# A change to a kernel

A Trainium2 kernel in raw Bass. Each change is traced through the code before it is run; then its result is given, and at the end why.

## The inputs

From the reference program:

~~~python
kernel_name = 'mk_decoder_preln_d2_seqx_r8_7674d2'
~~~

The reference program's inputs, by name, type and shape:

~~~text
x: float32 [16, 64, 256]
ctx_2048: float32 [16, 64, 256]
pos_BxS2: int32 [16, 64]
itok_BxS_4096_4607: int32 [16, 64]
mask_BxS2_ik0: int32 [16, 64]
L0_attn_Wqkv_w: float32 [768, 256]
L0_attn_Wqkv_b: float32 [768]
L0_attn_out_w: float32 [256, 256]
L0_attn_out_b: float32 [256]
L0_xattn_Wq: float32 [256, 256]
L0_xattn_bq: float32 [256]
L0_xattn_Wk: float32 [256, 256]
L0_xattn_bk: float32 [256]
L0_xattn_Wv: float32 [256, 256]
L0_xattn_bv: float32 [256]
L0_xattn_Wo: float32 [256, 256]
L0_xattn_bo: float32 [256]
L0_xattn_ln_gamma: float32 [256]
L0_xattn_ln_beta: float32 [256]
L0_xattn_residual_scale: float32 []
L0_ffn_norm_w: float32 [256]
L0_ffn_gate_w: float32 [32, 256]
L0_ffn_w13: float32 [32, 256, 256]
L0_ffn_w2: float32 [32, 128, 256]
L0_ffn_shared_gate_w: float32 [256, 128]
L0_ffn_shared_up_w: float32 [256, 128]
L0_ffn_shared_down_w: float32 [128, 256]
L1_attn_w_qkv: float32 [768, 256]
L1_attn_w_o: float32 [256, 256]
L1_xattn_Wq: float32 [2048, 256]
L1_xattn_Wk: float32 [512, 256]
L1_xattn_Wv: float32 [512, 256]
L1_xattn_Wo: float32 [256, 2048]
L1_xattn_q_norm_w: float32 [128]
L1_xattn_k_norm_w: float32 [128]
L1_ffn_gate_w: float32 [64, 256]
L1_ffn_gu_w: float32 [64, 128, 256]
L1_ffn_dp_w: float32 [64, 256, 64]
L1_ffn_sh_gate_w: float32 [64, 256]
L1_ffn_sh_up_w: float32 [64, 256]
L1_ffn_sh_down_w: float32 [256, 64]
L1_ffn_sh_gate1_w: float32 [1, 256]
~~~

## The kernel

This version passes the check below. Parts that the changes do not touch are left out, as marked.

~~~python
import numpy as np
import concourse.bass as bass
from concourse import mybir
from contextlib import ExitStack
F32 = mybir.dt.float32
F16 = mybir.dt.float16
BF16 = mybir.dt.bfloat16
I32 = mybir.dt.int32
U32 = mybir.dt.uint32
ALU = mybir.AluOpType
ACT = mybir.ActivationFunctionType
AX = mybir.AxisListType
P = 128
B, S, D = 16, 64, 256
NT = B * S // P
DC = D // P
H = 16
HD = D // H
HG = P // HD
QH = 64 // HD
NP = H // 2
# ... lines 22 to 25 left out
class Store:
# ... lines 27 to 30 left out
    def sb(self, name, shape, dt=F32):
        return self.stack.enter_context(self.nc.sbuf_tensor(name, shape, dt))
# ... lines 33 to 41 left out
    def sems(self, prefix, names):
        return [self.sem(f"{prefix}_{n}") for n in names.split()]
# ... lines 44 to 60 left out
def there(n, count=NT):
    return type(n) is not int or 0 <= n < count
def attention16(nc, C, tag, kind, w, ahead=None, slots=None, split=None):
    cross, causal, biased = kind == "cross", kind == "causal", kind == "self"
    x, ident, hmask, neghalf, ctxT = C["x"], C["ident"], C["hmask"], C["neghalf"], C["ctxT"]
    m = Store(nc)
    with m.stack:
        sb, ps = m.sb, m.ps
# ... lines 69 to 90 left out
        else:
            mx = sb(f"{tag}mx", [P, H])
            nb = sb(f"{tag}nb", [P, H])
# ... lines 94 to 96 left out
        p_s = ps(f"{tag}ps", [P, 2, 512])
        p_t = ps(f"{tag}pt", [P, 2, 512])
# ... lines 99 to 107 left out
        (var_ok, rstd_ok, hn_ok, turned, hT_ok, qk_ok, q_out, k_out, v_ok, v_out, s_ok, s_out,
         exp_ok, pt_ok, pt_out, o_ok, o_out, ct_ok, ct_out, proj_ok, zeroed, dve_step, max_ok,
         dvar_ok, drstd_ok, r_step, l_step, res_ok, pool_step, ready, xb_ok) = m.sems(
# ... lines 111 to 120 left out
        def _(pool):
            pool.memset(V2[:, :, :, :, :], 0.0).then_inc(zeroed, 1)
            pool.wait_ge(zeroed, 1)
            for par in range(2):
                col = par * (HD + 1) + HD
                pool.memset(V2[64 * par:64 * par + 64, :, :, :, col:col + 1], 1.0).then_inc(zeroed, 1)
# ... lines 127 to 182 left out
        def _(act):
            def h_out(n):
                act.wait_ge(turned, n + 1)
                act.activation(hT[:, n % 2, :, :], p_h, ACT.Copy).then_inc(hT_ok, 1)
            def q_copy(n):
                u = n % 2
                act.wait_ge(qk_ok, n + 1)
                if causal:
                    act.activation(qT[:, u, :, :], p_qg, ACT.Copy).then_inc(q_out, 1)
                else:
                    for g in range(DC):
                        ins = act.activation(qT[:, u, g, :], p_qg[:, g, :], ACT.Identity, bias=(bk if cross else bq)[:, g:g + 1])
                    ins.then_inc(q_out, 1)
            def exps(n):
                u = n % 2
                act.wait_ge(s_out, n + 1)
                if cross:
                    act.activation(sc[:, u, :, :], sc[:, u, :, :], ACT.Exp, scale=QSCALE).then_inc(exp_ok, 1)
                    return
                for h in range(H):
                    ins = act.activation(sc[:, u, h, :], p_sc[:, h, :], ACT.Exp, bias=nb[:, h:h + 1], scale=QSCALE)
                ins.then_inc(exp_ok, 1)
            def pt_copy(n):
                act.wait_ge(pt_ok, n + 1)
                act.activation(PT[:, n % 2, :, :], p_tp, ACT.Copy).then_inc(pt_out, 1)
            def ct_copy(n):
                act.wait_ge(ct_ok, n + 1)
                act.activation(cT[:, n % 2, :, :], p_o[:, 0:D].rearrange("p (c t) -> p c t", c=DC), ACT.Copy).then_inc(ct_out, 1)
# ... lines 211 to 222 left out
            for n in range(NT):
                exps(n)
# ... lines 225 to 237 left out
        def _(pe):
            def turn(n):
# ... lines 240 to 242 left out
                for c in range(DC):
                    ins = pe.transpose(p_h[:, c, :], hn[:, n % 2, P * c:P * c + P], ident[:, :])
# ... lines 245 to 259 left out
            def scores(n):
# ... lines 261 to 263 left out
                if n >= 1:
                    pe.wait_ge(s_out if cross else exp_ok, n)
                if causal:
                    for r in range(2):
                        pe.matmul(p_s[:, r, :], ident16[:, :], cmask16[:, :, :].rearrange("p h k -> p (h k)"),
                                  start=True, stop=False, skip_group_check=True)
                for g in range(DC):
                    for b in range(2):
                        ts = slice(S * b, S * b + S)
                        if not cross:
                            for r in range(2):
                                rows = slice(64 * r, 64 * r + 64)
                                ins = pe.matmul(p_s[S * b:S * b + S, r, 256 * g:256 * g + 256], qT[rows, u, g, ts],
                                                KB[rows, g, :, ts], start=not causal, stop=True, skip_group_check=causal)
                        else:
                            for par in range(2):
                                for r in range(2):
                                    rows = slice(64 * r, 64 * r + 64)
                                    ins = pe.matmul(p_st[S * par:S * par + S, r, 2 * g:2 * g + 2, ts],
                                                    qT[rows, u, g, ts], KB[rows, g, par:QH:2, ts], start=True, stop=True)
                ins.then_inc(s_ok, 1)
            def turn_probs(n):
                pe.wait_ge(exp_ok, n + 1)
                for j in range(NP):
                    ins = pe.transpose(p_tp[:, j, :], sc[:, n % 2, 2 * j:2 * j + 2, :].rearrange("p a k -> p (a k)"), ident[:, :])
                ins.then_inc(pt_ok, 1)
            def pv(n):
                u = n % 2
                pe.wait_ge(exp_ok if cross else pt_out, n + 1)
# ... lines 293 to 295 left out
                E = sc[:, u, :, :].rearrange("p (a c) k -> p a (c k)", c=2)
                for j in range(NP):
                    pr = pair_of(j)
                    for b in range(2):
                        lhs = (E if cross else PT[:, u, :, :])[:, j, S * b:S * b + S]
                        ins = pe.matmul(p_o[S * b:S * b + S, OW * pr:OW * pr + OW], lhs, V2[:, u, pr, b, :], start=True, stop=True)
                ins.then_inc(o_ok, 1)
            def turn_ctx(n):
                pe.wait_ge(o_out, n + 1)
                for c in range(DC):
                    ins = pe.transpose(p_o[:, P * c:P * c + P], cn[:, n % 2, P * c:P * c + P], ident[:, :])
                ins.then_inc(ct_ok, 1)
            def project(n):
# ... lines 309 to 311 left out
                ins.then_inc(proj_ok, 1)
# ... lines 313 to 340 left out
        def _(dve):
# ... lines 342 to 363 left out
            def v_copy(n):
                u = n % 2
                dve.wait_ge(v_ok, n + 1)
                for b in range(2):
                    for par in range(2):
                        src = p_v[S * b:S * b + S, 0:D].rearrange("p (n a d) -> p n a d", a=2, d=HD)[:, :, par, :]
                        dst_ = V2[64 * par:64 * par + 64, u, :, b, par * (HD + 1):par * (HD + 1) + HD]
                        if causal:
                            ins = dve.tensor_copy(dst_, src)
                        else:
                            bias = bv[S * b:S * b + S, :].rearrange("p (n a d) -> p n a d", a=2, d=HD)[:, :, par, :]
                            ins = dve.tensor_tensor(dst_, src, bias, ALU.add)
                ins.then_inc(v_out, 1)
            def soft(n):
                u = n % 2
                dve.wait_ge(s_ok, n + 1)
                if cross:
                    E = sc[:, u, :, :].rearrange("p (r a c) k -> p r a (c k)", r=2, c=2)
                    for b in range(2):
                        ts = slice(S * b, S * b + S)
                        ins = dve.tensor_scalar(E[:, :, :, ts], p_st[:, :, :, ts], -50.0 / QSCALE, C["hi"][:, 2 * n + b:2 * n + b + 1],
# ... lines 385 to 387 left out
                dve.tensor_reduce(mx[:, :], p_sc, AX.X, ALU.max).then_inc(max_ok, 1)
                dve.wait_ge(max_ok, n + 1)
                dve.tensor_scalar(nb[:, :], mx[:, :], -QSCALE, None, ALU.mult).then_inc(s_out, 1)
            def o_norm(n):
                u, sums = n % 2, O[:, :, HD]
                dve.wait_ge(o_ok, n + 1)
# ... lines 394 to 405 left out
                dve.tensor_tensor(cn[:, u, :].rearrange("p (h d) -> p h d", d=HD), O[:, :, 0:HD], bcast(rs[:, 0, :], 2, HD),
                                  ALU.mult).then_inc(o_out, 1)
            def residual(n):
                u, proj = n % 2, p_o[:, D:2 * D]
                dve.wait_ge(proj_ok, n + 1)
# ... lines 411 to 426 left out
            if causal:
                dve.tensor_copy(ident16[:, :], ident[:, :])
# ... lines 429 to 459 left out
XH, KVH, XD = 16, 4, 128
XSCALE = float(1.0 / np.sqrt(np.float32(XD)))
RH = XD // 2
KEYS = 2 * S
# ... lines 464 to 470 left out
class Split:
    COLS = DC * (XH + 2 * KVH) * XD
    def __init__(self, g, loaded):
        self.raw = g.sb("xraw", [P, self.COLS])
        self.parts = g.sb("xparts", [P, 2, self.COLS], F16)
        self.loaded, self.high_ok, self.low_ok = loaded, g.sem("xw_high_ok"), g.sem("xw_low_ok")
    def share(self, n):
        return bass.ds(n * (self.COLS // NT), self.COLS // NT)
    def high(self, act, n):
        if type(n) is int and n == 0:
            act.wait_ge(self.loaded, 64)
        act.activation(self.parts[:, 0, self.share(n)], self.raw[:, self.share(n)], ACT.Copy, scale=W_UP)
        act.activation(self.raw[:, self.share(n)], self.raw[:, self.share(n)], ACT.Copy, scale=W_UP).then_inc(self.high_ok, 1)
    def low(self, pool, n):
        pool.wait_ge(self.high_ok, n + 1)
# ... lines 486 to 553 left out
def attention128(nc, C, w):
    x, ident, neghalf, ctxT = C["x"], C["ident"], C["neghalf"], C["ctxT"]
    tc, ts = C["rope"].tab_c, C["rope"].tab_s
    m = Store(nc)
    NSQ = XH + 2 * KVH
    with m.stack:
        sb, ps = m.sb, m.ps
# ... lines 561 to 569 left out
        sv = sb("xsv", [P, NSQ])
        sr = sb("xsr", [P, NSQ])
        V = sb("xV", [P, 2, 2, KVH, XD])
        QT = sb("xQT", [P, 2, XH, S])
        KT = sb("xKT", [P, 2 * KVH, KEYS])
        hs = sb("xhs", [P, 2, 2, DC, P], F16)
# ... lines 576 to 581 stand in the diff
        OT = sb("xOT", [P, XH, 2, S])
        p_r = [ps(f"xpr{i}", [P, 4, XD]) for i in range(2)]
        p_t = [ps(f"xpt{i}", [P, 4, P]) for i in range(2)]
# ... lines 585 to 603 stand in the diff
            def root(n, u):
                pool.wait_ge(var_ok, n + 1)
                pool.tensor_tensor(mv[:, u, 3:4], mv[:, u, 2:3], neghalf[:, 0:1], ALU.pow).then_inc(rstd_ok, 1)
            def add(n, k):
                pool.wait_ge(rope_ok, n * 6 + k + 1)
                blk = qr[:, 4 * k:4 * k + 4, :]
                pool.tensor_tensor(blk, blk, t2[:, k % 2, :, :], ALU.add).then_inc(add_ok, 1)
            def rms_root(n, part):
                pool.wait_ge(ms_ok, n * 2 + part + 1)
                c = RMS[part]
                pool.tensor_tensor(sr[:, c], sv[:, c], neghalf[:, 0:1].to_broadcast([P, c.stop - c.start]), ALU.pow).then_inc(sr_ok, 1)
            def step(n1, u1):
# ... lines 616 to 619 left out
                if type(n1) is not int or 1 <= n1 < NT - 1:
                    root(n1 + 1, 1 - u1)
# ... lines 622 to 633 left out
        def _(act):
            def turned(j, dst, src):
                act.wait_ge(t_ok, j + 1)
                act.activation(dst, src, ACT.Copy).then_inc(t_out, 1)
            def own(t):
                return t.rearrange("p c (b k) -> p c b k", b=2)
            def h_out(n, u, j, bank):
                act.wait_ge(t_ok, j + 1)
# ... lines 642 to 647 stand in the diff
                    turned(j, dst.rearrange("p b h q -> p h b q"), p_t[bank][:, :, :].rearrange("p h (b q) -> p h b q", b=2))
                else:
                    turned(j, KT[:, 4 * (i - 4):4 * (i - 4) + 4, :], p_t[bank][:, :, :])
            def square(n, k):
                act.wait_ge(r_ok, n * 8 + k + 1)
                act.activation(sq[:, SQI[k] % 2, :, :], p_r[k % 2][:, :, :], ACT.Square).then_inc(sq_ok, 1)
# ... lines 654 to 664 stand in the diff
                turned(j, PT[:, k % 2, :, :], p_t[bank][:, :, :])
            def o_copy(n, u, k):
                act.wait_ge(o_ok, n * 4 + k + 1)
                act.activation(OT[:, 8 * (k % 2):8 * (k % 2) + 8, k // 2, :],
                               p_o[(u + k) % 2][:, :].rearrange("p (h q) -> p h q", q=S), ACT.Copy).then_inc(o_out, 1)
            def early(n, u):
                h_out(0, 0, 0, 0)
                for k in (0, 1, 2, 3, 4):
                    square(0, k)
                    if k == 1:
                        h_out(1, 1, 1, 1)
                v_copy(0, 0, 5)
                square(0, 6)
                v_copy(0, 0, 7)
# ... lines 679 to 684 stand in the diff
                qk_out(base + T_K[0], 4, bank(T_K[0]))
# ... lines 686 to 703 stand in the diff
                pt_copy(n, 3, base + T_P[3], bank(T_P[3]))
# ... lines 705 to 728 stand in the diff
                o_copy(n, u, 3)
            skewed(act, early, mixed, late)
        @block.tensor
        def _(pe):
            def turn_h(n, u, j, bank):
# ... lines 734 to 740 stand in the diff
                pe.wait_ge(*freed[k])
                i = 0
                for c in range(DC):
                    for sw, sx in PASSES:
                        if k < 4:
                            lhs, rhs = hs[:, u, sx, c, :], wq[:, sw, c, 512 * k:512 * k + 512]
# ... lines 747 to 751 left out
            def scores(n, k):
                b, half = k // 2, k % 2
                pe.wait_ge(exp_ok, n * 4 + max(k - 1, 0))
                for i in range(4):
                    h = 8 * half + 2 * i
                    ins = pe.matmul(p_s[k % 2][:, i, :], QT[:, b, h:h + 2, :].rearrange("p h q -> p (h q)"),
                                    KT[:, KVH * b + h // 4, :], start=True, stop=True)
                ins.then_inc(s_ok, 1)
            def turn_probs(n, k, j, bank):
                pe.wait_ge(e_ok, n * 4 + k + 1)
                pe.wait_ge(t_out, j - 1)
                for i in range(4):
                    ins = pe.transpose(p_t[bank][:, i, :], E[:, 4 * k + i, :], ident[:, :])
                ins.then_inc(t_ok, 1)
            def pv(n, u, k, j):
                pe.wait_ge(t_out, j + 1)
                if k == 1:
                    pe.wait_ge(x_ok, n)
                else:
                    pe.wait_ge(o_out, n * 4 + max(k - 1, 0))
# ... lines 772 to 776 left out
                ins.then_inc(o_ok, 1)
            def project(n, u, quarter):
                if quarter == 0:
                    pe.wait_ge(o_out, n * 4 + 4)
                for h in range(4 * quarter, 4 * quarter + 4):
                    ins = pe.matmul(p_o[u][:, 0:D], OT[:, h, :, :].rearrange("p b q -> p (b q)"), wo[:, h, :],
                                    start=(h == 0), stop=(h == XH - 1))
# ... lines 784 to 806 stand in the diff
                    if there(n - 1):
                        project(n - 1, 1 - u, quarter)
                pe.wait_ge(t_out, base - 1)
                fill(n1, u1, 0)
                turn_qk(n, 4, base + T_K[0], bank(T_K[0]))
                project_before(0)
                fill(n1, u1, 1)
                turn_qk(n, 5, base + T_K[1], bank(T_K[1]))
                project_before(1)
                pe.wait_ge(t_out, base + 2)
                scores(n, 0)
                fill(n1, u1, 2)
                scores(n, 1)
                project_before(2)
                fill(n1, u1, 3)
                project_before(3)
                pe.wait_ge(ctx_ok, n1 + 1)
                fill(n1, u1, 4)
                turn_probs(n, 0, base + T_P[0], bank(T_P[0]))
                fill(n1, u1, 5)
# ... lines 827 to 830 left out
                scores(n, 3)
                fill(n1, u1, 6)
                turn_probs(n, 2, base + T_P[2], bank(T_P[2]))
                turn_qk(n1, 0, base + T_Q[0], bank(T_Q[0]))
                fill(n1, u1, 7)
                turn_probs(n, 3, base + T_P[3], bank(T_P[3]))
# ... lines 837 to 847 stand in the diff
                turn_qk(n, 5, base + 1, bank(1))
                for quarter in range(4):
                    project(n - 1, 1 - u, quarter)
                pe.wait_ge(t_out, base + 2)
                scores(n, 0)
                scores(n, 1)
# ... lines 854 to 867 left out
        def _(dve):
# ... lines 869 to 879 left out
            def low(n, u, bank):
                own = lambda t: t.rearrange("p c (b k) -> p c b k", b=2)
                dve.wait_ge(high_ok, n + 1)
                dve.scalar_tensor_tensor(hs[:, u, 1, :, :], p_t[bank][:, 0:DC, :], H_UP, hs[:, u, 0, :, :], ALU.mult, ALU.subtract)
                dve.scalar_tensor_tensor(kv[:, u, 1, :, :, S:KEYS], own(p_t[bank][:, 0:DC, :]), H_UP, kv[:, u, 0, :, :, S:KEYS],
                                         ALU.mult, ALU.subtract).then_inc(t_out, 1)
                dve.wait_ge(chigh_ok, n + 1)
                dve.scalar_tensor_tensor(kv[:, u, 1, :, :, 0:S], own(ctxT[:, :, bass.ds(n * P, P)]), H_UP, kv[:, u, 0, :, :, 0:S],
                                         ALU.mult, ALU.subtract).then_inc(ctx_ok, 1)
            def rope(n, i):
# ... lines 890 to 893 left out
                if type(n) is not int or n * 6 + i > 1:
                    dve.wait_ge(add_ok, n * 6 + i - 1)
# ... lines 896 to 898 left out
                dve.tensor_tensor(blk, src[:, :, :], bcast(cosw, 1, 4), ALU.mult)
                for half in range(2):
                    mine, other = slice(RH * half, RH * half + RH), slice(RH * (1 - half), RH * (1 - half) + RH)
                    ins = dve.tensor_tensor(t2[:, i % 2, :, mine], src[:, :, other], bcast(sinw[:, mine], 1, 4), ALU.mult)
                ins.then_inc(rope_ok, 1)
            def mean_square(n, part):
# ... lines 905 to 920 stand in the diff
                dve.reciprocal(rc[:, c], sm[:, c]).then_inc(rc_ok, 1)
                dve.wait_ge(rc_ok, n * 4 + k + 1)
                dve.tensor_tensor(E[:, c, :], E[:, c, :], bcast(rc[:, c], 2, KEYS), ALU.mult).then_inc(e_ok, 1)
            def residual(n, u):
                dve.wait_ge(proj_ok, n + 1)
                dve.tensor_tensor(tile_of(n), tile_of(n), p_o[u][:, 0:D], ALU.add).then_inc(x_ok, 1)
            dve.wait_ge(C["rope"].made, 8)
            def early(n, u):
# ... lines 929 to 932 left out
                norm_b(1, 1)
                for i in range(4):
                    rope(0, i)
                    if i == 0:
                        low(1, 1, 1)
                mean_square(0, 0)
# ... lines 939 to 952 stand in the diff
                normalise(n, 1)
                if there(n - 1):
                    residual(n - 1, 1 - u)
# ... lines 956 to 983 stand in the diff
            skewed(dve, early, mixed, late)
SQI = {0: 0, 1: 1, 2: 2, 3: 3, 4: 4, 6: 5}
RING = (0, 1, 2, 3, 4, 6)
RMS = (slice(0, XH), slice(XH, XH + 2 * KVH))
E1, K1, I1 = 64, 8, 64
NPAIR = E1 // 2 + 1
WROWS = 2 * NPAIR
CH = 512
NCH = B * S // CH
def moe_dense(nc, C, a, out):
    x, ident, neghalf = C["x"], C["ident"], C["neghalf"]
    m = Store(nc)
    wt_dram = nc.dram_tensor("wt_dram", [WROWS, B * S], F32, kind="Internal").ap()
    with m.stack:
        hs = m.sb("m1hs", [P, 2, DC, B * S], F16)
# ... lines 999 to 1003 left out
        high_ok, prep_ok = m.sems("m1", "high_ok prep_ok")
        def load_raw(sp, p, u):
            sp.dma_start(raw[:, u, :], a["m1_w"][bass.ds(p, 1), :, :].rearrange("a p n -> p (a n)")).then_inc(w_in[u], 16)
        def low_part(pool, p, u):
            pool.wait_ge(high_ok, p + 1)
            pool.tensor_tensor(ws[:, u, 1, :], raw[:, u, :], ws[:, u, 0, :], ALU.subtract).then_inc(prep_ok, 1)
        def scaled_raw(act, u):
            act.activation(raw[:, u, :], raw[:, u, :], ACT.Copy, scale=W_UP).then_inc(high_ok, 1)
        r = Store(nc)
        with r.stack:
# ... lines 1014 to 1029 left out
            WT = r.sb("m1WT", [WROWS, B * S])
            p_t = [r.ps(f"m1pt{i}", [P, DC, P]) for i in range(2)]
            p_l = [r.ps(f"m1pl{i}", [P, 512]) for i in range(2)]
            p_w = [r.ps(f"m1pw{i}", [P, CH]) for i in range(NCH)]
            (loaded, stat_ok, var_ok, rstd_ok, hn_ok, t_ok, hT_ok, hi_ok, lo_ok, l_ok, lg_ok, top_ok, ex_ok,
             step, W_ok, w_ok, WT_ok, stored) = r.sems(
                "m1", "loaded stat_ok var_ok rstd_ok hn_ok t_ok hT_ok hi_ok lo_ok l_ok lg_ok top_ok ex_ok"
                      " step W_ok w_ok WT_ok stored")
            with nc.Block() as block:
# ... lines 1039 to 1055 left out
                def _(act):
                    def inputs(n, u):
                        act.wait_ge(t_ok, n + 1)
                        act.activation(hT[:, u, :, :], p_t[u][:, :, :], ACT.Copy).then_inc(hT_ok, 1)
                        act.activation(hs[:, 0, :, bass.ds(n * P, P)], p_t[u][:, :, :], ACT.Copy, scale=H_UP).then_inc(hi_ok, 1)
                    def logits(n, u):
                        act.wait_ge(l_ok, n + 1)
                        act.activation(lg[:, bass.ds(n, 1), :].rearrange("p a e -> p (a e)"), p_l[u][:, 0:E1 + 1], ACT.Copy).then_inc(lg_ok, 1)
                    def mixed(n, u, n1, u1):
                        inputs(n1, u1)
# ... lines 1066 to 1068 left out
                    act.activation(sg1[:, :, :], lg[:, :, E1:E1 + 1], ACT.Exp, scale=-1.0).then_inc(ex_ok, 1)
                    act.wait_ge(top_ok, NT + 1)
                    act.activation(ex[:, :, :], df[:, :, :], ACT.Exp).then_inc(ex_ok, 1)
                    for p in range(NR):
                        act.wait_ge(w_in[p], 16)
                        act.activation(ws[:, p, 0, :], raw[:, p, :], ACT.Copy, scale=W_UP)
                        scaled_raw(act, p)
                    for q in range(NCH):
                        act.wait_ge(w_ok, q + 1)
                        act.activation(WT[:, CH * q:CH * q + CH], p_w[q][0:WROWS, :], ACT.Copy).then_inc(WT_ok, 1)
                @block.tensor
                def _(pe):
                    def turn(n, u):
                        pe.wait_ge(hn_ok, n + 1)
                        if type(n) is not int or n >= 2:
                            pe.wait_ge(lo_ok, n - 1)
                        for c in range(DC):
                            ins = pe.transpose(p_t[u][:, c, :], hn[:, u, P * c:P * c + P], ident[:, :])
                        ins.then_inc(t_ok, 1)
                    def route(n, u):
                        pe.wait_ge(hT_ok, n + 1)
                        if type(n) is not int or n >= 1:
# ... lines 1091 to 1095 left out
                    def mixed(n, u, n1, u1):
                        turn(n1, u1)
# ... lines 1098 to 1100 left out
                    for n in range(NT):
                        o = P * n % CH
                        ins = pe.transpose(p_w[P * n // CH][0:WROWS, o:o + P], W[:, n, :], ident[:, :])
# ... lines 1104 to 1106 left out
                def _(dve):
# ... lines 1108 to 1116 left out
                    def norm(n, u):
                        if type(n) is not int or n >= 2:
                            dve.wait_ge(t_ok, n - 1)
# ... lines 1120 to 1122 left out
                    def low(n, u):
                        dve.wait_ge(hi_ok, n + 1)
                        cols = bass.ds(n * P, P)
                        dve.scalar_tensor_tensor(hs[:, 1, :, cols], p_t[u][:, :, :], H_UP, hs[:, 0, :, cols],
                                                 ALU.mult, ALU.subtract).then_inc(lo_ok, 1)
                    def mixed(n, u, n1, u1):
                        norm(n1, u1)
# ... lines 1130 to 1152 left out
        yT = m.sb("m1yT", [P, DC, B * S])
        e = Store(nc)
        with e.stack:
            Wb = e.sb("m1Wb", [P, NR, B * S])
# ... lines 1157 to 1163 left out
            (g_ok, u_ok, silu_ok, sw_ok, act_ok, ah_ok, al_ok, y_ok, yT_ok, turned, x_ok, out_ok) = e.sems(
                "e1", "g_ok u_ok silu_ok sw_ok act_ok ah_ok al_ok y_ok yT_ok turned x_ok out_ok")
# ... lines 1166 to 1176 left out
            def is_pair(p):
                return type(p) is not int or 0 <= p < NPAIR
            with nc.Block() as block:
                @block.sync
                def _(sp):
                    def load_b(p, u):
                        for h in range(2):
                            sp.dma_start(Wb[64 * h:64 * h + 64, u, :],
                                         wt_dram[bass.ds(p * 2 + h, 1), :].to_broadcast([64, B * S])).then_inc(b_in[u], 16)
# ... lines 1186 to 1195 left out
                    for n in range(NT):
                        sp.wait_ge(x_ok, n + 1)
# ... lines 1198 to 1200 left out
                def _(pool):
                    def pair(p, u, r):
                        if is_pair(p + 2) and not (type(p) is int and p == 0):
# ... lines 1204 to 1206 left out
                def _(act):
                    def silu(j, q):
                        act.wait_ge(g_ok, j + 1)
                        act.activation(sg[:, q, :], p_g[q][:, :], ACT.Silu, scale=1.0 / (H_UP * W_UP)).then_inc(silu_ok, 1)
                    def ahigh(j, q):
                        act.wait_ge(act_ok, j + 1)
                        act.activation(ap[:, q, 0, :], ac[:, q, :], ACT.Copy).then_inc(ah_ok, 1)
                    silu(0, 0)
                    def pair(p, u, r):
                        prep = is_pair(p + 2) and not (type(p) is int and p == 0)
                        u2 = (u + 2) % NR
                        ahigh(p * 2, 0)
                        if prep:
                            act.wait_ge(w_in[u2], (r + (u > 0)) * 16 + 16)
                            act.wait_ge(y_ok, p * 2)
                            act.activation(ws[:, u2, 0, :], raw[:, u2, :], ACT.Copy, scale=W_UP)
# ... lines 1223 to 1229 left out
                    for q in range(NCH):
                        act.wait_ge(y_ok, 2 * NPAIR - 1 + q)
                        for c in range(DC):
                            act.activation(yT[:, c, CH * q:CH * q + CH], p_y[c][q][:, :], ACT.Copy, scale=1.0 / W_UP).then_inc(yT_ok, 1)
                @block.tensor
                def _(pe):
                    def hidden(p, u, q):
                        j = p * 2 + q
                        pe.wait_ge(prep_ok, p + 1)
                        if not (type(p) is int and p == 0):
# ... lines 1240 to 1248 left out
                    def down(p, u, q):
                        j = p * 2 + q
                        first, last = (type(p) is int and p == k for k in (0, NPAIR - 1))
# ... lines 1252 to 1266 left out
                    for n in range(NT):
                        pe.wait_ge(yT_ok, DC * (P * n // CH + 1))
                        if n >= 4:
                            pe.wait_ge(x_ok, n - 3)
                        for c in range(DC):
                            ins = pe.transpose(turns_in[n % 4][:, P * c:P * c + P], yT[:, c, P * n:P * n + P], ident[:, :])
                        ins.then_inc(turned, 1)
                @block.vector
                def _(dve):
# ... lines 1276 to 1300 left out
                    for n in range(NT):
                        dve.wait_ge(turned, n + 1)
                        dve.tensor_tensor(x[:, n, :], x[:, n, :], turns_in[n % 4][:, 0:D], ALU.add).then_inc(x_ok, 1)
E0, K0, I0 = 32, 4, 128
CAP = 2 * B * S * K0 // E0
# ... lines 1306 to 1308 left out
class SlotRows:
# ... lines 1310 to 1323 left out
    def weigh(self, act, n, u):
        act.wait_ge(self.fetched[u], (n - u) * 8 * K0 + 16 * K0)
        for k in range(K0):
            w = self.w4[:, bass.ds(n, 1), k:k + 1].rearrange("p a k -> p (a k)")
            ins = act.activation(self.rows[:, u, k, :], self.rows[:, u, k, :], ACT.Copy, scale=w)
# ... lines 1329 to 1341 left out
def moe_slots(nc, C, a, rows):
    x, ident, neghalf = C["x"], C["ident"], C["neghalf"]
# ... lines 1344 to 1346 left out
    with m.stack:
        hs = m.sb("m0hs", [P, 2, DC, B * S], F16)
# ... lines 1349 to 1359 left out
        sin, sh_ok, sl_ok, gh_ok, gl_ok, dh_ok, dl_ok = m.sems("m0", "sin sh_ok sl_ok gh_ok gl_ok dh_ok dl_ok")
        def load_g(sp, k, u):
            if type(k) is not int or k >= 2:
# ... lines 1363 to 1379 left out
        with r.stack:
# ... lines 1381 to 1407 left out
            p_t = [r.ps(f"m0pt{i}", [P, DC, P]) for i in range(2)]
            p_l = [r.ps(f"m0pl{i}", [P, 512]) for i in range(2)]
            p_p = [r.ps(f"m0pp{i}", [P, 512]) for i in range(2)]
            (loaded, const_ok, stat_ok, var_ok, rstd_ok, ms_ok, rr_ok, hn_ok, h2_ok, t_ok, hT_ok, hi_ok, lo_ok,
             l_ok, lg_ok, top_ok, df_ok, ex_ok, step, M_ok, pos_ok, slot_ok) = r.sems(
                "m0", "loaded const_ok stat_ok var_ok rstd_ok ms_ok rr_ok hn_ok h2_ok t_ok hT_ok hi_ok lo_ok"
                      " l_ok lg_ok top_ok df_ok ex_ok step M_ok pos_ok slot_ok")
            with nc.Block() as block:
# ... lines 1416 to 1443 left out
                def _(act):
                    def inputs(n, u):
                        act.wait_ge(t_ok, n + 1)
                        act.activation(hT[:, u, :, :], p_t[u][:, :, :], ACT.Copy).then_inc(hT_ok, 1)
                        act.activation(hs[:, 0, :, bass.ds(n * P, P)], p_t[u][:, :, :], ACT.Copy, scale=H_UP).then_inc(hi_ok, 1)
                    def logits(n, u):
                        act.wait_ge(l_ok, n + 1)
                        act.activation(lg[:, bass.ds(n, 1), :].rearrange("p a e -> p (a e)"), p_l[u][:, 0:E0], ACT.Copy).then_inc(lg_ok, 1)
                    def high(w, raw, done):
                        act.activation(w, raw, ACT.Copy, scale=W_UP)
                        act.activation(raw, raw, ACT.Copy, scale=W_UP).then_inc(done, 1)
                    for g in range(2):
# ... lines 1456 to 1469 left out
                        act.activation(ex[:, HT * g:HT * g + HT, :], df[:, HT * g:HT * g + HT, :], ACT.Exp).then_inc(ex_ok, 1)
                @block.tensor
                def _(pe):
                    def turn(n, u):
# ... lines 1474 to 1478 left out
                        ins.then_inc(t_ok, 1)
# ... lines 1480 to 1590 left out
        with e.stack:
# ... lines 1592 to 1603 left out
            p_s = [e.ps(f"m0ps{i}", [P, CH]) for i in range(2)]
            xin = [e.sem(f"e0_xin{u}") for u in range(2)]
            stored = [e.sem(f"e0_stored{u}") for u in range(2)]
            (su_ok, ssilu_ok, sact_ok, sah_ok, sal_ok, sy_ok, sx_ok,
             xt_ok, xh_ok, xl_ok, gu_ok, silu_ok, act_ok, ah_ok, al_ok, y_ok, yo_ok) = e.sems(
# ... lines 1609 to 1620 left out
            with nc.Block() as block:
# ... lines 1622 to 1664 left out
                def _(act):
                    for q in range(NCH):
                        act.wait_ge(su_ok, q + 1)
                        act.activation(ssg[:, q, :], p_s[0][:, :], ACT.Silu, scale=1.0 / (H_UP * W_UP)).then_inc(ssilu_ok, 1)
                        act.wait_ge(sact_ok, q + 1)
                        act.activation(sap[:, q, 0, :], sac[:, q, :], ACT.Copy).then_inc(sah_ok, 1)
                    def x_high(k, u):
                        act.wait_ge(xt_ok, k + 1)
                        act.activation(xs[:, u, 0, :, :], p_x[u][:, :, :], ACT.Copy, scale=H_UP).then_inc(xh_ok, 1)
                    def silu(k, u):
                        act.wait_ge(gu_ok, k + 1)
                        act.activation(sg[:, u, :], p_h[u][:, 0, :], ACT.Silu, scale=1.0 / (H_UP * W_UP)).then_inc(silu_ok, 1)
                    def a_high(k, u):
                        act.wait_ge(act_ok, k + 1)
                        act.activation(ap[:, u, 0, :], ac[:, u, :], ACT.Copy).then_inc(ah_ok, 1)
                    def y_out(k, u):
# ... lines 1681 to 1683 left out
                        act.activation(yo[:, u, :, :], p_y[u][:, :, :], ACT.Copy, scale=1.0 / W_UP).then_inc(yo_ok, 1)
# ... lines 1685 to 1816 left out
def decoder(nc, a, out):
    g = Store(nc, last=True)
    with g.stack:
        C = {"x": g.sb("x", [P, NT, D]), "ident": g.sb("ident", [P, P]), "hmask": g.sb("hmask", [P, QH]),
# ... lines 1821 to 1823 left out
        C["slots_in"] = nc.dram_tensor("slots_in", [SLOTS, D], F32, kind="Internal").ap()
        C["slots_out"] = nc.dram_tensor("slots_out", [SLOTS, D], F32, kind="Internal").ap()
# ... lines 1826 to 1838 left out
        w_x = {"wo": g.sb("xwo", [P, XH, D]), "loaded": g.sem("x_loaded")}
# ... lines 1840 to 1899 left out
    for tag, qkv, bias, wo, bo in (("a0", "L0_attn_Wqkv_w", "L0_attn_Wqkv_b", "L0_attn_out_w", "L0_attn_out_b"),
                                   ("a1", "L1_attn_w_qkv", None, "L1_attn_w_o", None)):
# ... lines 1902 to 1946 left out
~~~

## The check

Each version is built for the chip and then run in the instruction-level simulator with its race detector on. The run must end, and the outputs must be finite and agree with the reference within bounds. A version can fail by a data race, a semaphore race, a deadlock, NaN or inf, wrong values, a read of memory that it has not written, or a refusal by the build. The simulator fills memory that was never written with NaN and refuses most reads of bytes that still belong to an earlier tile.

## Change 1, to the kernel above

~~~diff
--- before.py
+++ after.py
@@ -576,6 +576,7 @@
         E = sb("xE", [P, XH, KEYS])
         mx = sb("xmx", [P, XH])
         nb = sb("xnb", [P, XH])
+        rq = sb("xrq", [P, 2, XH])
         sm = sb("xsm", [P, XH])
         rc = sb("xrc", [P, XH])
         PT = sb("xPT", [P, 2, 4, P])
@@ -585,19 +586,15 @@
         p_s = [ps(f"xps{i}", [P, 4, KEYS]) for i in range(2)]
         p_o = [ps(f"xpo{i}", [P, 512]) for i in range(2)]
         (stat_ok, var_ok, rstd_ok, hn_ok, ctx_ok, r_ok, sq_ok, rope_ok, v_out, add_ok, ms_ok, sr_ok, ss_ok,
-         scaled, t_ok, t_out, s_ok, max_ok, nb_ok, exp_ok, rc_ok, e_ok, o_ok, o_out, proj_ok, x_ok, high_ok, chigh_ok) = m.sems(
+         scaled, t_ok, t_out, rq_out_ok, s_ok, max_ok, nb_ok, exp_ok, rc_ok, e_ok, o_ok, o_out, proj_ok, x_ok, high_ok, chigh_ok) = m.sems(
             "x", "stat_ok var_ok rstd_ok hn_ok ctx_ok r_ok sq_ok rope_ok v_out add_ok ms_ok sr_ok ss_ok"
-                 " scaled t_ok t_out s_ok max_ok nb_ok exp_ok rc_ok e_ok o_ok o_out proj_ok x_ok high_ok chigh_ok")
-        FIRST_T, STEP_T = 6, 11
+                 " scaled t_ok t_out rq_out_ok s_ok max_ok nb_ok exp_ok rc_ok e_ok o_ok o_out proj_ok x_ok high_ok chigh_ok")
+        FIRST_T, STEP_T = 7, 11
         T_K, T_P, T_Q, T_H = (0, 1), (2, 3, 4, 6), (5, 7, 8, 10), 9
         def turns(n, u):
-            base = n * STEP_T + FIRST_T
-            if type(n) is int and n == NT - 1:
-                base -= 1
-                return base, lambda k: (base + k) % 2
-            return base, lambda k: (u + k) % 2
-        def t_q(n, i):
-            return T_Q[i] - (i == 3 and not there(n + 2))
+            return n * STEP_T + FIRST_T, lambda k: (u + k + 1) % 2
+        def roots_of(bank):
+            return p_t[bank][:, DC, 0:XH]
         block = m.stack.enter_context(nc.Block())
         @block.gpsimd
         def _(pool):
@@ -642,6 +639,9 @@
                 act.activation(hs[:, u, 0, :, :], p_t[bank][:, 0:DC, :], ACT.Copy, scale=H_UP)
                 act.activation(kv[:, u, 0, :, :, S:KEYS], own(p_t[bank][:, 0:DC, :]), ACT.Copy, scale=H_UP).then_inc(high_ok, 1)
                 act.activation(kv[:, u, 0, :, :, 0:S], own(ctxT[:, :, bass.ds(n * P, P)]), ACT.Copy, scale=H_UP).then_inc(chigh_ok, 1)
+            def rq_out(j, u, bank):
+                act.wait_ge(t_ok, j + 1)
+                act.activation(rq[:, u, :], roots_of(bank), ACT.Copy, scale=XSCALE).then_inc(rq_out_ok, 1)
             def qk_out(j, i, bank):
                 if i < 4:
                     dst = QT[:, :, 4 * i:4 * i + 4, :]
@@ -654,11 +654,11 @@
             def v_copy(n, u, k):
                 act.wait_ge(r_ok, n * 8 + k + 1)
                 act.activation(V[:, u, (k - 5) // 2, :, :], p_r[k % 2][:, :, :], ACT.Copy, scale=1.0 / (H_UP * W_UP)).then_inc(v_out, 1)
-            def exps(n, k):
+            def exps(n, u, k):
                 act.wait_ge(nb_ok, n * 4 + k + 1)
                 for i in range(4):
                     c = 4 * k + i
-                    ins = act.activation(E[:, c, :], p_s[k % 2][:, i, :], ACT.Exp, bias=nb[:, c:c + 1], scale=XSCALE,
+                    ins = act.activation(E[:, c, :], p_s[k % 2][:, i, :], ACT.Exp, bias=nb[:, c:c + 1], scale=rq[:, u, c:c + 1],
                                          accum_out=sm[:, c:c + 1])
                 ins.then_inc(exp_ok, 1)
             def pt_copy(n, k, j, bank):
@@ -679,6 +679,8 @@
                 act.wait_ge(t_out, 2)
                 for i in range(4):
                     qk_out(2 + i, i, i % 2)
+                rq_out(6, 0, 0)
+                act.wait_ge(rq_out_ok, 1)
             def mixed(n, u, n1, u1):
                 base, bank = turns(n, u)
                 square(n1, 0)
@@ -686,18 +688,18 @@
                 square(n1, 1)
                 qk_out(base + T_K[1], 5, bank(T_K[1]))
                 square(n1, 2)
-                exps(n, 0)
+                exps(n, u, 0)
                 square(n1, 3)
-                exps(n, 1)
+                exps(n, u, 1)
                 square(n1, 4)
                 pt_copy(n, 0, base + T_P[0], bank(T_P[0]))
                 v_copy(n1, u1, 5)
                 pt_copy(n, 1, base + T_P[1], bank(T_P[1]))
                 o_copy(n, u, 0)
-                exps(n, 2)
+                exps(n, u, 2)
                 o_copy(n, u, 1)
                 square(n1, 6)
-                exps(n, 3)
+                exps(n, u, 3)
                 pt_copy(n, 2, base + T_P[2], bank(T_P[2]))
                 qk_out(base + T_Q[0], 0, bank(T_Q[0]))
                 v_copy(n1, u1, 7)
@@ -705,24 +707,24 @@
                 qk_out(base + T_Q[1], 1, bank(T_Q[1]))
                 o_copy(n, u, 2)
                 qk_out(base + T_Q[2], 2, bank(T_Q[2]))
+                rq_out(base + T_H, u1, bank(T_H))
                 if there(n + 2):
                     h_out(n + 2, u, base + T_H, bank(T_H))
                 o_copy(n, u, 3)
-                if there(n + 2):
-                    act.wait_ge(t_out, base + T_H + 1)
-                qk_out(base + t_q(n, 3), 3, bank(t_q(n, 3)))
+                act.wait_ge(t_out, base + T_H + 1)
+                qk_out(base + T_Q[3], 3, bank(T_Q[3]))
             def late(n, u):
                 base, bank = turns(n, u)
                 qk_out(base, 4, bank(0))
                 qk_out(base + 1, 5, bank(1))
-                exps(n, 0)
-                exps(n, 1)
+                exps(n, u, 0)
+                exps(n, u, 1)
                 pt_copy(n, 0, base + 2, bank(2))
                 pt_copy(n, 1, base + 3, bank(3))
                 o_copy(n, u, 0)
-                exps(n, 2)
+                exps(n, u, 2)
                 o_copy(n, u, 1)
-                exps(n, 3)
+                exps(n, u, 3)
                 pt_copy(n, 2, base + 4, bank(4))
                 pt_copy(n, 3, base + 5, bank(5))
                 o_copy(n, u, 2)
@@ -734,7 +736,14 @@
                 pe.wait_ge(hn_ok, n + 1)
                 for c in range(DC):
                     ins = pe.transpose(p_t[bank][:, c, :], hn[:, u, P * c:P * c + P], ident[:, :])
-                ins.then_inc(t_ok, 1)
+                return ins
+            def turn_rq(n, bank):
+                pe.wait_ge(sr_ok, n * 2 + 1)
+                for b in range(2):
+                    for par in range(2):
+                        ins = pe.matmul(roots_of(bank)[S * par:S * par + S, NP * b:NP * b + NP], ident[:, S * b:S * b + S],
+                                        sr[:, par:XH:2], start=True, stop=True)
+                return ins
             def fill(n, u, k, first=False):
                 freed = {0: (rope_ok, n * 6), 1: (v_out, n * 2), 2: (rope_ok, n * 6 + 1), 3: (rope_ok, n * 6 + 2),
                          4: (rope_ok, n * 6 + 3), 5: (rope_ok, n * 6 + 4), 6: (rope_ok, n * 6 + 5), 7: (v_out, n * 2 + 1)}
@@ -784,23 +793,28 @@
                 if quarter == 3:
                     ins.then_inc(proj_ok, 1)
             def turn_qk(n, i, j, bank):
-                pe.wait_ge(scaled, n * 6 + i + 1)
+                if i < 4:
+                    pe.wait_ge(add_ok, n * 6 + i + 1)
+                else:
+                    pe.wait_ge(scaled, n * 2 + i - 3)
                 pe.wait_ge(t_out, j - 1)
                 for c in range(4):
                     ins = pe.transpose(p_t[bank][:, c, :], qr[:, 4 * i + c, :], ident[:, :])
                 ins.then_inc(t_ok, 1)
             pe.wait_ge(loaded, 64)
             def early(n, u):
-                turn_h(0, 0, 0, 0)
+                turn_h(0, 0, 0, 0).then_inc(t_ok, 1)
                 pe.wait_ge(t_out, 1)
                 for k in range(8):
                     if k == 2:
-                        turn_h(1, 1, 1, 1)
+                        turn_h(1, 1, 1, 1).then_inc(t_ok, 1)
                     if k == 4:
                         pe.wait_ge(ctx_ok, 1)
                     fill(0, 0, k)
                 for i in range(4):
                     turn_qk(0, i, 2 + i, i % 2)
+                pe.wait_ge(t_out, 5)
+                turn_rq(0, 0).then_inc(t_ok, 1)
             def mixed(n, u, n1, u1):
                 base, bank = turns(n, u)
                 def project_before(quarter):
@@ -837,11 +851,13 @@
                 turn_qk(n1, 1, base + T_Q[1], bank(T_Q[1]))
                 pv(n, u, 2, base + T_P[2])
                 turn_qk(n1, 2, base + T_Q[2], bank(T_Q[2]))
+                pe.wait_ge(t_out, base + T_H - 1)
+                ins = turn_rq(n1, bank(T_H))
                 if there(n + 2):
-                    pe.wait_ge(t_out, base + T_H - 1)
-                    turn_h(n + 2, u, base + T_H, bank(T_H))
+                    ins = turn_h(n + 2, u, base + T_H, bank(T_H))
+                ins.then_inc(t_ok, 1)
                 pv(n, u, 3, base + T_P[3])
-                turn_qk(n1, 3, base + t_q(n, 3), bank(t_q(n, 3)))
+                turn_qk(n1, 3, base + T_Q[3], bank(T_Q[3]))
             def late(n, u):
                 base, bank = turns(n, u)
                 turn_qk(n, 4, base, bank(0))
@@ -905,16 +921,18 @@
                 dve.wait_ge(ss_ok, n * 6 + (4, 6)[part])
                 dve.tensor_scalar(sv[:, RMS[part]], ss[:, RMS[part]], 1.0 / XD, 1e-6 * (H_UP * W_UP) ** 2, ALU.mult, ALU.add).then_inc(ms_ok, 1)
             def scale(n, i):
-                dve.wait_ge(sr_ok, n * 2 + i // 4 + 1)
+                dve.wait_ge(sr_ok, n * 2 + 2)
                 dve.wait_ge(add_ok, n * 6 + i + 1)
                 blk = qr[:, 4 * i:4 * i + 4, :]
                 dve.tensor_tensor(blk, blk, bcast(sr[:, 4 * i:4 * i + 4], 2, XD), ALU.mult).then_inc(scaled, 1)
-            def maxes(n, k):
+            def maxes(n, u, k):
                 c = slice(4 * k, 4 * k + 4)
                 dve.wait_ge(s_ok, n * 4 + k + 1)
                 dve.tensor_reduce(mx[:, c], p_s[k % 2][:, :, :], AX.X, ALU.max).then_inc(max_ok, 1)
                 dve.wait_ge(max_ok, n * 4 + k + 1)
-                dve.tensor_scalar(nb[:, c], mx[:, c], -XSCALE, None, ALU.mult).then_inc(nb_ok, 1)
+                if k == 0:
+                    dve.wait_ge(rq_out_ok, n + 1)
+                dve.scalar_tensor_tensor(nb[:, c], mx[:, c], -1.0, rq[:, u, c], ALU.mult, ALU.mult).then_inc(nb_ok, 1)
             def normalise(n, k):
                 c = slice(4 * k, 4 * k + 4)
                 dve.wait_ge(exp_ok, n * 4 + k + 1)
@@ -939,14 +957,14 @@
                 rope(0, 4)
                 rope(0, 5)
                 mean_square(0, 1)
-                for i in range(6):
+                for i in range(4, 6):
                     scale(0, i)
             def mixed(n, u, n1, u1):
                 rope(n1, 0)
                 rope(n1, 1)
-                maxes(n, 0)
+                maxes(n, u, 0)
                 rope(n1, 2)
-                maxes(n, 1)
+                maxes(n, u, 1)
                 normalise(n, 0)
                 rope(n1, 3)
                 mean_square(n1, 0)
@@ -956,28 +974,26 @@
                 rope(n1, 4)
                 if there(n + 2):
                     norm_a(n + 2, u)
-                maxes(n, 2)
-                scale(n1, 0)
-                maxes(n, 3)
+                maxes(n, u, 2)
+                maxes(n, u, 3)
                 normalise(n, 2)
                 rope(n1, 5)
                 mean_square(n1, 1)
                 normalise(n, 3)
-                scale(n1, 1)
                 if there(n + 2):
                     norm_b(n + 2, u)
-                for i in range(2, 6):
+                for i in range(4, 6):
                     scale(n1, i)
                 if there(n + 2):
                     low(n + 2, u, turns(n, u)[1](T_H))
             def late(n, u):
-                maxes(n, 0)
-                maxes(n, 1)
+                maxes(n, u, 0)
+                maxes(n, u, 1)
                 residual(n - 1, 1 - u)
                 normalise(n, 0)
                 normalise(n, 1)
-                maxes(n, 2)
-                maxes(n, 3)
+                maxes(n, u, 2)
+                maxes(n, u, 3)
                 normalise(n, 2)
                 normalise(n, 3)
                 residual(n, u)
~~~

### Trace

1. The diff, hunk by hunk.
- Buffers: adds `rq` `[P, 2, XH]` fp32, 128 bytes per partition.
- Semaphores: adds `rq_out_ok`. `FIRST_T` goes from 6 to 7 and `STEP_T` stays 11. `turns` loses its last-step case and its bank becomes `(u + k + 1) % 2`. `t_q` goes. `roots_of(bank)` names columns 256..271 of `p_t[bank]`.
- ACT: adds `rq_out`. `exps` takes `scale=rq[:, u, c:c+1]`. `early` adds `rq_out(6, 0, 0)` and a wait on `rq_out_ok`. `mixed` adds `rq_out(base + T_H, ...)`, and its wait on `t_out` for `T_H` becomes unconditional. `late` only passes `u`.
- PE: `turn_h` returns its instruction. `turn_rq` is added (four small matmuls). `turn_qk` waits on `add_ok` for i < 4 and on `scaled` at `n * 2 + i - 3` otherwise. `early` and `mixed` call `turn_rq`.
- DVE: `scale` is called for i = 4, 5 only and waits `sr_ok` at `n * 2 + 2`. `maxes` forms `nb` from `rq`, with a wait on `rq_out_ok`.

2. Does the small matmul place the roots where `exps` reads them? `turn_rq` gives out[64*par + m, 8*b + j] = sr[64*b + m, par + 2*j], since the stationary operand is `ident[:, 64b:64b+64]` and the moving one is 8 columns. In `scores`, k = 2b + half and i use heads h = 8*half + 2i + par on partition 64*par + q, and land in column c = 4k + i = 8b + 4*half + i. With j = 4*half + i, the head is 2j + par. The layouts agree.

3. Is the arithmetic kept? `nb` = (mx * -1) * rq, and rq holds XSCALE times a positive root, so the maximum commutes with it. RoPE is linear, so scaling Q after it is equivalent. K is still scaled by `scale(n, 4)` and `scale(n, 5)`. `ACT.Exp` takes a `[P,1]` scale and bias, which the Trainium skill's ScalarE page allows.

4. Do the roots and the h transposes clobber each other in one bank? `turn_h` writes columns 0..255 and `turn_rq` columns 256..271. Every matmul is its own start/stop group, and by the skill's PSUM page a first matmul clears bits, not data. Nothing is accumulated afterwards, so this closes.

5. Counts on `scaled`: two increments per tile. For n = 0, i = 4 waits for 1 and i = 5 waits for 2; for n = 1 the waits are 3 and 4. These agree. `sr_ok` has two increments per tile, so `n * 2 + 2` covers the K part.

6. `t_ok` in `early`: `turn_h(0)` gives 1, `turn_h(1)` gives 2, four `turn_qk` give 6 and `turn_rq` gives 7. `rq_out(6, 0, 0)` waits for 7, which is met. Before `turn_rq` PE waits `t_out` >= 5. Turn 4 used bank 0 and its copy is the fifth `t_out`, so bank 0 is free. This closes.

7. `t_out` in `early`. The increments are in `turned` (`.then_inc(t_out, 1)`) and in DVE's `low`. `low` for tiles 0 and 1 gives 2: ACT's printed `act.wait_ge(t_out, 2)` and PE's `pe.wait_ge(t_out, 1)` fit this, though the call for tile 0 falls in left-out lines. Four `qk_out` calls give 6. The seventh turn is taken by `rq_out`, which ends `.then_inc(rq_out_ok, 1)` and leaves `t_out` alone. `h_out` increments `high_ok` and `chigh_ok`. So `t_out` is 6 after `early`, while `FIRST_T` is 7. The old constant 6 equals this total, which confirms the count.

8. Does that missing unit stop anything? First trip: `mixed(0, 0, 1, 1)`, base = 7, banks 1, 0, 1, ...
- PE: `pe.wait_ge(t_out, base - 1)` needs 6 and is met.
- PE: `turn_qk(0, 4, 7, 1)` waits `scaled` 1 and `t_out` 6, both met, and `t_ok` becomes 8.
- ACT: `qk_out(7, 4, 1)` waits `t_ok` 8 and `t_out` becomes 7.
- PE: `turn_qk(0, 5, 8, 0)` waits `t_out` 7, met; `t_ok` becomes 9.
- ACT: `qk_out(8, 5, 0)` brings `t_out` to 8.
- PE: `pe.wait_ge(t_out, base + 2)` needs 9.

9. Can anyone supply the ninth? ACT's next `turned` is `pt_copy(0, 0, ...)`, behind `square(1, 2)` and `exps(0, 0, 0)`. `square(1, 2)` waits `r_ok` 11, which comes from `fill(1, 1, 2)` on PE, after the stopped wait. `exps` waits on `nb_ok`, which needs `s_ok`, also after it. DVE's next `low` is for tile 2; before it come `maxes(0, 0, 0)`, which waits `s_ok` 1, and its own `high_ok` wait on ACT's `h_out(2)`. Both lie behind PE. Pool's visible work increments `rstd_ok`, `add_ok` and `sr_ok`. The cycle is closed: PE waits for `t_out` 9, and every later incrementer waits for PE.

10. Does anything fail before the stop? Roots in bank 0: `turn_qk(0, 5, 8, 0)` overwrites bank 0 only after `t_out` 7, which comes from ACT's `qk_out(7, ...)`, queued behind `rq_out` and behind `act.wait_ge(rq_out_ok, 1)`. So the read of the roots is complete. `turn_qk(0, 4, 7, 1)` writes bank 1, whose last copy is the sixth `t_out`. `sr` is read by `turn_rq(0)` after `sr_ok` 1. Its next writer, `rms_root(1, 0)`, needs `mean_square(1, 0)`, which follows `rope(1, 3)` and so a `fill` that is never issued. No race precedes the stop.

11. The rewrite of `qr` by `rope(1, 0)` against the transposes of tile 0: `rope` consumes `fill(1, 1, 0)`, which PE issues after `turn_qk(0, 0)`. PE matmuls complete in program order by the skill's TensorE page. The exact wait line in `rope` is left out, but the printed path shows the order if it waits on `r_ok`.

12. A second place: at n = 6, `there(8)` is false, so `low` is absent and turn `T_H` yields no `t_out`, yet `act.wait_ge(t_out, base + T_H + 1)` is unconditional. That would stop too, for the same reason. In middle trips `low` supplies the eleventh increment, so those are balanced among themselves.

13. Legality: the matmul outputs start at partitions 0 and 64, with 8 columns inside one bank. The ACT read of PSUM into SBUF is fp32. Nothing here is refused by a rule on the pages. One more semaphore and 128 bytes are small.

14. Weighing: the missing `t_out` increment for turn 6 is met on every schedule, in the first `mixed` trip, before any score is formed. The one at n = 6 lies behind it. The forecast is a hang, with PE at `t_out` >= 9 while the semaphore holds 8.

Verdict before the run: it deadlocks (chance of passing: 3 in 100).

### Result

The version deadlocked.

~~~text
DeadlockException: Deadlock detected!
simulate(): machine quiescent with 26 timeline(s) still parked — deadlock:
  core 0 I-4642: parked on SemWait { wait: SyncWait { sync_type: semaphore, id: 124, ant_name: Some("x_rope_ok"), wait_mode: sem_ge_imm, wait_value: Some(9), wait_reg: None }, receive_overhead_ns: 35 }
  core 0 I-4829: parked on SemWait { wait: SyncWait { sync_type: semaphore, id: 122, ant_name: Some("x_r_ok"), wait_mode: sem_ge_imm, wait_value: Some(11), wait_reg: None }, receive_overhead_ns: 8 }
[cut]
~~~

## Trying a fix

Steps 7 to 9 found this fault, step 12 its twin at n = 6. `x_r_ok` 11 is ACT in `square(1, 2)`; `x_rope_ok` 9 is Pool in `add(1, 2)`. Both need PE past `t_out` 9. Turns without `low` need their own `t_out` increment.

~~~diff
--- before.py
+++ after.py
@@ -640,7 +640,12 @@
                 act.activation(kv[:, u, 0, :, :, S:KEYS], own(p_t[bank][:, 0:DC, :]), ACT.Copy, scale=H_UP).then_inc(high_ok, 1)
                 act.activation(kv[:, u, 0, :, :, 0:S], own(ctxT[:, :, bass.ds(n * P, P)]), ACT.Copy, scale=H_UP).then_inc(chigh_ok, 1)
-            def rq_out(j, u, bank):
+            def rq_out(j, u, bank, alone):
                 act.wait_ge(t_ok, j + 1)
-                act.activation(rq[:, u, :], roots_of(bank), ACT.Copy, scale=XSCALE).then_inc(rq_out_ok, 1)
+                if alone:
+                    act.activation(rq[:, u, :], roots_of(bank), ACT.Copy).then_inc(t_out, 1)
+                    act.wait_ge(t_out, j + 1)
+                    act.activation(rq[:, u, :], rq[:, u, :], ACT.Copy, scale=XSCALE).then_inc(rq_out_ok, 1)
+                else:
+                    act.activation(rq[:, u, :], roots_of(bank), ACT.Copy, scale=XSCALE).then_inc(rq_out_ok, 1)
             def qk_out(j, i, bank):
                 if i < 4:
@@ -680,5 +685,5 @@
                 for i in range(4):
                     qk_out(2 + i, i, i % 2)
-                rq_out(6, 0, 0)
+                rq_out(6, 0, 0, True)
                 act.wait_ge(rq_out_ok, 1)
             def mixed(n, u, n1, u1):
@@ -708,5 +713,5 @@
                 o_copy(n, u, 2)
                 qk_out(base + T_Q[2], 2, bank(T_Q[2]))
-                rq_out(base + T_H, u1, bank(T_H))
+                rq_out(base + T_H, u1, bank(T_H), not there(n + 2))
                 if there(n + 2):
                     h_out(n + 2, u, base + T_H, bank(T_H))
~~~

The copy out of PSUM now brings `t_out` to 7 after `early` and to `base + 10` at n = 6, so both later waits can be met. The in-place scaling follows a wait on that copy, and `rq_out_ok` still counts one per tile. Middle trips keep `low` as the only increment of that turn. The remaining risk is a second fault in the untested new path, such as a left-out line that depends on the old count of `scaled`. Chance of passing: 86 in 100.

The patched version passed the check.

The run bears out that turn 6 lacked one increment of `t_out`, as the turn at n = 6 did by the printed code; the patched version was not run on a chip. The patch cures the fault: where `low` is absent, `t_out` follows the read of PSUM. It gives up a little: in those two turns ACT makes a second pass over `rq` and waits for its own copy first. No run tested either call alone.

## Why change 1 failed

The rule comes from the code: `turns` numbers the turns, and each must raise `t_out` once. Before the change `FIRST_T` was 6 for six raising turns, and the last step had no `T_H` turn, so `t_q` and `base -= 1` closed the gap. A chip would stop as well: the printed code shows no other increment that could meet the wait, and the skill's hang guide lists unsatisfiable semaphore waits as a cause.

The trace in hindsight. The forecast of a hang was right, and steps 7 to 9 decided it. Step 7 placed `low` for tile 0 in left-out lines, and step 11 rested on the unprinted wait in `rope`; the result supports the first and does not settle the second. The second fault, step 12 at n = 6, was not reached in the failing run; the patched version lacks it, because `rq_out` raises `t_out` there when `there(n + 2)` is false.

To carry over. When a change adds a turn to a numbered ring and raises its base constant, count the increments of the semaphore that the later waits use, in the prologue, in a middle trip and in the last trip. Check that each numbered turn raises that one exactly once, by whichever consumer ends the turn; a semaphore of the new consumer's own does not stand in for it.
